# A change to a kernel

A Trainium2 kernel in raw Bass. Each change is traced through the code before it is run; then its result is given, and at the end why.

## The reference

~~~python
import numpy as np
import jax
import jax.numpy as jnp
def _softmax(x, axis=-1):
    return jax.nn.softmax(x, axis=axis)
def _gelu(x):
    return jax.nn.gelu(x, approximate=True)
def _silu(x):
    return jax.nn.silu(x)
def _sigmoid(x):
    return jax.nn.sigmoid(x)
def _layernorm(x, axis=-1, eps=1e-05):
    m = jnp.mean(x, axis=axis, keepdims=True)
    v = jnp.var(x, axis=axis, keepdims=True)
    return (x - m) / jnp.sqrt(v + eps)
def _scatter_add(tgt, idx, src, axis=0):
    return tgt.at[idx].add(src)
def _segment_sum(src, seg, n):
    return jax.ops.segment_sum(src, seg, n)
kernel_name = 'mk_rec_standalone_d1_rec_r8_c248be'
def setup_inputs(seed: int=0):
    np.random.seed(seed)
    _w = jnp.asarray
    def _rec_inputs():
        import jax
        import jax.numpy as jnp
        _rk = jax.random.key(seed)
        r_feature = -0.0002422 + 0.999987 * jax.random.normal(jax.random.fold_in(_rk, 1), (512, 200, 64), jnp.float32)
        return r_feature
    r_feature = _rec_inputs()
    def _L0_rec_setup():
        import jax, jax.numpy as jnp
        import numpy as np
        B, F, E = (256, 200, 64)
        key = jax.random.key(seed)
        k1, k2 = jax.random.split(key)
        feature = jax.random.normal(k1, (B, F, E), dtype=jnp.float32)
        weight = 0.01 * jax.random.normal(k2, (F, E, E), dtype=jnp.float32)
        return {'feature': feature, 'weight': weight}
    _L0_rec_all = _L0_rec_setup()
    _L0_rec_in = {k: v for k, v in _L0_rec_all.items() if k in ('weight',)}
    del _L0_rec_all
    return {'r_feature': r_feature, 'L0_rec_weight': _L0_rec_in['weight']}
def reference(r_feature, L0_rec_weight):
    import jax
    import jax.numpy as jnp
    def _L0_rec_ref(feature, weight):
        import jax, jax.numpy as jnp
        import numpy as np
        B, F, E = (256, 200, 64)
        bilinear = jnp.einsum('bie,ied->bid', feature, weight)
        out = jnp.einsum('bid,bjd->bij', bilinear, feature)
        return out
    y = _L0_rec_ref(r_feature, L0_rec_weight)
    return y
_drawn_inputs = setup_inputs
def setup_inputs(seed=0):
    import zlib
    import numpy as np
    out = dict(_drawn_inputs(seed))
    spreads = {}
    factors = {}
    for name, (base, spread) in spreads.items():
        noise = np.random.default_rng([zlib.crc32(name.encode()), seed]).standard_normal(out[name].shape)
        drawn = base * np.exp(spread * noise) if base else spread * noise
        out[name] = jnp.asarray(drawn.astype(out[name].dtype))
    for name, factor in factors.items():
        out[name] = (out[name] * factor).astype(out[name].dtype)
    return out
~~~

## The kernel

This version passes the check below.

~~~python
import concourse.bass as bass
from concourse import mybir
F32 = mybir.dt.float32
BATCH, FIELDS, EMB = 512, 200, 64
GROUPS = 4
HALVES = 2
QUADS = BATCH // GROUPS // 4
HALF_SAMPLES = 2 * QUADS
CHUNK, CHUNKS = 64, 3
TAIL, TAIL_FIRST, TAIL_TILE = 8, 192, 32
PART = FIELDS // 2
PIECES = 4
PIECE_QUADS = QUADS // PIECES
X_STRIPS = 2
X_LOADS = PIECES * X_STRIPS
PART1_AFTER = (1, 2, 3, 4, 5, 6, 7, 7)
BANK = 512
BANK_PAIRS = 4
BANK_FIELDS = BANK // HALF_SAMPLES
MIX_FIELDS = 2 * BANK_FIELDS
MIX_UNITS = CHUNK // MIX_FIELDS
TILES = QUADS // 4
MIX_AFTER = (1, 3, 5, 6)
TAIL_MIX_AFTER = 6
LAST_WAITED = MIX_AFTER[(PART - CHUNK) // MIX_FIELDS]
TAIL_CHUNK = [1] * (GROUPS - 1) + [CHUNKS - 1]
TAIL_AFTER = [(2, 4)] * (GROUPS - 1) + [(5, 7)]
SLOTS = 6
WARM_UPS = 8
STRIPS = 2
STRIP_STORES = STRIPS * 16
W_OWN = FIELDS // 2
OWN_FIELDS = MIX_FIELDS // 2
W_CUTS = [OWN_FIELDS * n for n in range(MIX_UNITS)] + [CHUNK // 2, CHUNK, W_OWN]
def own_index(field):
    unit, r = divmod(field, MIX_FIELDS)
    own = min(MIX_FIELDS, FIELDS - unit * MIX_FIELDS) // 2
    return r // own, unit * OWN_FIELDS + r % own
def half_rows(h):
    return slice(h * EMB, (h + 1) * EMB)
def next_chunk(g, c):
    return (g, c + 1) if c + 1 < CHUNKS else (g + 1, 0)
def walk(score, tail, mix, tail_mix):
    n = 0
    for m in range(MIX_UNITS):
        mix(n, 0, 0, m)
        n += 1
    for g in range(GROUPS):
        for c in range(CHUNKS):
            for t in range(TILES):
                for u in range(2):
                    score(n, g, c, t, u)
                    n += 1
                if c == TAIL_CHUNK[g] and t in TAIL_AFTER[g]:
                    tail(n, g, TAIL_AFTER[g].index(t))
                    n += 1
                to, chunk = next_chunk(g, c)
                if t in MIX_AFTER and to < GROUPS:
                    mix(n, to, chunk, MIX_AFTER.index(t))
                    n += 1
                if c == 0 and t == TAIL_MIX_AFTER:
                    tail_mix(n, g)
                    n += 1
def count_copies():
    copies, readers, number, tiles = [], [], {}, []
    def add(n, act, dve, banks, *key):
        a, d = copies[-1] if copies else (0, 0)
        copies.append((a + act, d + dve))
        readers.append(banks)
        number[key] = n
    def score(n, g, c, t, u):
        add(n, u == 0, u == 1, ((u,), (u,)), "score", g, c, t, u)
        if u == 1:
            tiles.append(("score", g, c, t))
    def tail(n, g, e):
        add(n, e == 0, e == 1, ((e,), (e,)), "tail", g, e)
        if e == 1:
            tiles.append(("tail", g))
    def mix(n, g, c, m):
        add(n, 1 if m % 2 == 0 else 2, 2 if m % 2 == 0 else 1, ((m % 2,), (1 - m % 2,)), "mix", g, c, m)
    def tail_mix(n, g):
        add(n, 1, 1, ((0, 1), ()), "tail_mix", g)
    walk(score, tail, mix, tail_mix)
    return copies, readers, number, tiles
COPIES, READERS, NUMBER, OUT_TILES = count_copies()
TILE_OF = {tile: k for k, tile in enumerate(OUT_TILES)}
def build(nc, x, weight, out, out_tail):
    sb = lambda name, shape: nc.alloc_sbuf_tensor(name, shape, F32)
    w_sb = sb("w_sb", [128, 2, W_OWN, EMB])
    x_sb = sb("x_sb", [128, 3, QUADS, PART, 2])
    mixed = sb("mixed", [128, 2, QUADS, CHUNK, 2])
    tails = sb("tails", [128, QUADS, 2 * TAIL_TILE // (2 * TAIL), HALVES, TAIL])
    tile = sb("tile", [128, SLOTS, 2, HALVES, 2 * FIELDS])
    psum = nc.alloc_psum_tensor("psum", [128, 2 * BANK_PAIRS, BANK], F32)
    sem = nc.alloc_semaphore
    zeroed = sem("zeroed")
    w_loaded = [sem(f"w_loaded{n}") for n in range(len(W_CUTS) - 1)]
    w_crossed = [sem("w_crossed_act"), sem("w_crossed_dve"), sem("w_crossed_pool")]
    part0_loaded = [sem(f"part0_loaded{b}") for b in range(2)]
    part1_loaded = [sem(f"part1_loaded{p}") for p in range(PIECES)]
    unit_ready = sem("unit_ready")
    copied = [sem("copied_act"), sem("copied_dve")]
    slot_out = [sem(f"slot_out{s}") for s in range(SLOTS)]
    def x_piece(n):
        p, i = divmod(n, X_STRIPS)
        return p, slice(i, None, X_STRIPS), slice(p * PIECE_QUADS, (p + 1) * PIECE_QUADS)
    def load_part0(eng, g, n):
        p, strip, quads = x_piece(n)
        eng.dma_start(x_sb[strip, 2 * (g % 2), quads], x[g, 0, strip, quads]).then_inc(part0_loaded[g % 2], 16)
    def load_part1(eng, g, n):
        p, strip, quads = x_piece(n)
        eng.dma_start(x_sb[strip, 1, quads], x[g, 1, strip, quads]).then_inc(part1_loaded[p], 16)
    with nc.Block() as block:
        @block.sync
        def _(sp):
            def load_w(n):
                own = slice(W_CUTS[n], W_CUTS[n + 1])
                sp.dma_start(w_sb[:, 0, own, :], weight[:, own, :]).then_inc(w_loaded[n], 16)
            load_w(0)
            for n in range(X_LOADS):
                load_part0(sp, 0, n)
            for n in range(1, MIX_UNITS):
                load_w(n)
            for n in range(X_LOADS):
                load_part1(sp, 0, n)
            for n in range(MIX_UNITS, len(W_CUTS) - 1):
                load_w(n)
            for k, (kind, g, *rest) in enumerate(OUT_TILES):
                to = out_tail[g] if kind == "tail" else out[g, rest[0], rest[1]]
                for e in range(2):
                    n = NUMBER[("tail", g, e) if kind == "tail" else ("score", g, *rest, e)]
                    sp.wait_ge(copied[e], COPIES[n][e])
                    if k == len(OUT_TILES) - 1:
                        sp.dma_start(to[:, e], tile[:, k % SLOTS, e]).then_inc(slot_out[k % SLOTS], 16)
                if k < len(OUT_TILES) - 1:
                    for i in range(STRIPS):
                        sp.dma_start(to[i::STRIPS], tile[i::STRIPS, k % SLOTS]).then_inc(slot_out[k % SLOTS], 16)
                if kind == "score" and g + 1 < GROUPS:
                    c, t = rest
                    if c == 0:
                        load_part0(sp, g + 1, t)
                    if c == CHUNKS - 1:
                        for n in range(X_LOADS):
                            if PART1_AFTER[n] == t:
                                load_part1(sp, g + 1, n)
            for s in range(SLOTS):
                sp.wait_ge(slot_out[s], STRIP_STORES * len(range(s, len(OUT_TILES), SLOTS)))
        @block.gpsimd
        def _(pool):
            nc.gpsimd.memset(tails[:], 0.0).then_inc(zeroed, 1)
            done = 0
            units = list(range(MIX_UNITS, CHUNKS * MIX_UNITS))
            for unit in units[:MIX_UNITS] + [CHUNKS * MIX_UNITS] + units[MIX_UNITS:]:
                own = slice(unit * OWN_FIELDS, min((unit + 1) * OWN_FIELDS, W_OWN))
                pool.wait_ge(w_loaded[MIX_UNITS if unit < 2 * MIX_UNITS else MIX_UNITS + 1], 16)
                for h in range(HALVES):
                    if done:
                        pool.wait_ge(w_crossed[2], done)
                    nc.gpsimd.tensor_copy(w_sb[half_rows(h), 1, own, :], w_sb[half_rows(1 - h), 0, own, :]).then_inc(
                        w_crossed[2], 1)
                    done += 1
        @block.tensor
        def _(pe):
            def wait_bank(n, b):
                old = n - BANK_PAIRS
                if old >= 0:
                    for e in READERS[old][b]:
                        if b == 0 or e not in READERS[old][0]:
                            pe.wait_ge(copied[e], COPIES[old][e])
            def wait_copies(n):
                for e in range(2):
                    pe.wait_ge(copied[e], COPIES[n][e])
            def wait_part0(g):
                pe.wait_ge(part0_loaded[g % 2], 16 * X_LOADS * (g // 2 + 1))
            def wait_part1(g, p):
                pe.wait_ge(part1_loaded[p], 16 * X_STRIPS * (g + 1))
            def w_field(h, field):
                own, place = own_index(field)
                return w_sb[half_rows(h), 0 if own == h else 1, place, :]
            def x_field(g, h, field):
                part = 1 if field >= PART else 2 * (g % 2)
                return x_sb[half_rows(h), part, :, field % PART, :]
            def x_sample(g, h, quad, pair):
                return x_sb[half_rows(h), g % 2:g % 2 + 2, quad, :, pair]
            def mix(n, g, c, m):
                first = c * CHUNK + m * MIX_FIELDS
                if c == 0 and m == 0:
                    wait_part0(g)
                if g == 0 and c == 0:
                    pe.wait_ge(w_loaded[m], 16)
                    for e in range(2):
                        pe.wait_ge(w_crossed[e], m + 1)
                elif g == 0:
                    pe.wait_ge(w_crossed[2], 2 * ((c - 1) * MIX_UNITS + m + 1 + (c > 1)))
                if first <= PART < first + MIX_FIELDS:
                    for p in range(4 * LAST_WAITED // PIECE_QUADS + 1, PIECES):
                        wait_part1(g, p)
                bank = n % BANK_PAIRS * 2
                for r in range(BANK_FIELDS):
                    for swap in range(2):
                        field = first + swap * BANK_FIELDS + r
                        if r == 0:
                            wait_bank(n, swap)
                        for h in range(HALVES):
                            last = nc.tensor.matmul(
                                psum[half_rows(h ^ swap), bank + swap, r * HALF_SAMPLES:(r + 1) * HALF_SAMPLES],
                                w_field(h, field), x_field(g, h, field), start=True, stop=True)
                last.then_inc(unit_ready, 1)
            def warm_up():
                pe.wait_ge(zeroed, 1)
                zeros = tails[:, 0:8].rearrange("p q b h r -> p (q b h r)")
                for _ in range(WARM_UPS):
                    nc.tensor.matmul(psum[:, 2 * BANK_PAIRS - 1, :], zeros[:, 0:128], zeros, start=True, stop=True)
            def tail_mix(n, g):
                wait_bank(n, 0)
                if g == 0:
                    pe.wait_ge(w_crossed[2], 2 * (MIX_UNITS + 1))
                for r in range(TAIL):
                    for h in range(HALVES):
                        last = nc.tensor.matmul(
                            psum[half_rows(h), n % BANK_PAIRS * 2, r * HALF_SAMPLES:(r + 1) * HALF_SAMPLES],
                            w_field(h, TAIL_FIRST + r), x_field(g, h, TAIL_FIRST + r),
                            start=True, stop=True)
                last.then_inc(unit_ready, 1)
            def score(n, g, c, t, u):
                if t == 0 and u == 0:
                    wait_copies(NUMBER["mix", g, c, MIX_UNITS - 1])
                if c == 0 and u == 0 and t <= LAST_WAITED and 4 * t % PIECE_QUADS == 0:
                    wait_part1(g, 4 * t // PIECE_QUADS)
                for a in range(2):
                    quad = 4 * t + 2 * u + a
                    for pair in range(2):
                        for h in range(HALVES):
                            if a == 0 and pair == 0:
                                wait_bank(n, h)
                            last = nc.tensor.matmul(
                                psum[half_rows(pair), n % BANK_PAIRS * 2 + h, a * FIELDS:(a + 1) * FIELDS],
                                mixed[half_rows(h), (CHUNKS * g + c) % 2, quad, :, pair],
                                x_sample(g, h, quad, pair), start=True, stop=True)
                last.then_inc(unit_ready, 1)
            def tail(n, g, e):
                if e == 0:
                    pe.wait_ge(zeroed, 1)
                    wait_copies(NUMBER["tail_mix", g])
                for half_unit in range(2):
                    wait_bank(n, half_unit)
                    for piece in range(2):
                        for pair in range(2):
                            for column in range(4):
                                quad = 16 * e + 8 * half_unit + 4 * piece + column
                                weights = tails[:, quad].rearrange("p b h r -> p (b h r)")
                                last = nc.tensor.matmul(
                                    psum[column * TAIL_TILE:(column + 1) * TAIL_TILE,
                                         n % BANK_PAIRS * 2 + half_unit, piece * FIELDS:(piece + 1) * FIELDS],
                                    weights[:, pair * TAIL_TILE:(pair + 1) * TAIL_TILE],
                                    x_sb[:, g % 2:g % 2 + 2, quad, :, pair], start=pair == 0, stop=pair == 1)
                last.then_inc(unit_ready, 1)
            warm_up()
            walk(score, tail, mix, tail_mix)
        def copies(eng, copy, engine):
            def copy_tile(n, k):
                if k >= SLOTS:
                    eng.wait_ge(slot_out[k % SLOTS], STRIP_STORES * (k // SLOTS))
                bank = n % BANK_PAIRS * 2
                copy(tile[:, k % SLOTS, engine], psum[:, bank:bank + 2, 0:2 * FIELDS]).then_inc(copied[engine], 1)
            def score(n, g, c, t, u):
                if u == engine:
                    eng.wait_ge(unit_ready, n + 1)
                    copy_tile(n, TILE_OF["score", g, c, t])
            def tail(n, g, e):
                if e == engine:
                    eng.wait_ge(unit_ready, n + 1)
                    copy_tile(n, TILE_OF["tail", g])
            def mix(n, g, c, m):
                eng.wait_ge(unit_ready, n + 1)
                swap = (m + engine) % 2
                source = psum[:, n % BANK_PAIRS * 2 + swap, :].rearrange(
                    "p (r q s) -> p q r s", r=BANK_FIELDS, q=QUADS)
                first = m * MIX_FIELDS + swap * BANK_FIELDS
                to = mixed[:, (CHUNKS * g + c) % 2, :, first:first + BANK_FIELDS, :]
                if swap:
                    for h in range(HALVES):
                        copy(to[half_rows(h)], source[half_rows(1 - h)]).then_inc(copied[engine], 1)
                else:
                    copy(to, source).then_inc(copied[engine], 1)
            def tail_mix(n, g):
                eng.wait_ge(unit_ready, n + 1)
                eng.wait_ge(zeroed, 1)
                source = psum[half_rows(engine), n % BANK_PAIRS * 2, :].rearrange(
                    "p (r q b) -> p q b r", r=TAIL, q=QUADS)
                copy(tails[half_rows(engine), :, 0:4:3, engine, :], source).then_inc(copied[engine], 1)
            for n in range(MIX_UNITS):
                own = slice(n * OWN_FIELDS, (n + 1) * OWN_FIELDS)
                eng.wait_ge(w_loaded[n], 16)
                copy(w_sb[half_rows(engine), 1, own, :], w_sb[half_rows(1 - engine), 0, own, :]).then_inc(
                    w_crossed[engine], 1)
            walk(score, tail, mix, tail_mix)
        @block.scalar
        def _(act):
            copies(act, nc.scalar.copy, 0)
        @block.vector
        def _(dve):
            copies(dve, nc.vector.tensor_copy, 1)
def kernel(r_feature, L0_rec_weight):
    import numpy as np
    import concourse.bacc as bacc
    from concourse.bass_utils import run_bass_kernel_spmd
    x = np.asarray(r_feature).reshape(GROUPS, HALVES, QUADS, 2, 2, PART, EMB)
    x = np.ascontiguousarray(x.transpose(0, 4, 1, 6, 2, 5, 3)).reshape(GROUPS, 2, HALVES * EMB, QUADS, PART, 2)
    w = np.empty((HALVES, EMB, W_OWN, EMB), np.float32)
    for field in range(FIELDS):
        own, place = own_index(field)
        w[own, :, place] = np.asarray(L0_rec_weight)[field]
    w = w.reshape(HALVES * EMB, W_OWN, EMB)
    nc = bacc.Bacc("TRN2", target_bir_lowering=False, num_devices=1)
    args = [nc.dram_tensor("x_dram", x.shape, F32, kind="ExternalInput").ap(),
            nc.dram_tensor("w_dram", w.shape, F32, kind="ExternalInput").ap()]
    shapes = {"out_dram": (GROUPS, CHUNKS, TILES, 128, 2, HALVES, 2 * FIELDS),
              "out_tail_dram": (GROUPS, 128, 2, HALVES, 2 * FIELDS)}
    args += [nc.dram_tensor(n, s, F32, kind="ExternalOutput").ap() for n, s in shapes.items()]
    build(nc, *args)
    r = run_bass_kernel_spmd(nc, [{"x_dram": x, "w_dram": w}], core_ids=[0]).results[0]
    rows = r["out_dram"].reshape(GROUPS, CHUNKS, TILES, 2, CHUNK, 2, HALVES, 2, FIELDS)
    rows = rows.transpose(0, 6, 2, 5, 7, 3, 1, 4, 8).reshape(GROUPS, HALVES, HALF_SAMPLES, TAIL_FIRST, FIELDS)
    tail = r["out_tail_dram"].reshape(GROUPS, 4, 2, HALVES, TAIL, 2, 2, 2, FIELDS)
    tail = tail.transpose(0, 3, 5, 6, 7, 1, 2, 4, 8).reshape(GROUPS, HALVES, HALF_SAMPLES, TAIL, FIELDS)
    whole = np.concatenate([rows, tail], axis=3)
    whole[1::2] = np.concatenate([whole[1::2, ..., PART:], whole[1::2, ..., :PART]], axis=-1)
    return whole.reshape(BATCH, FIELDS, FIELDS)
~~~

## The check

Each version is built for the chip and then run in the instruction-level simulator with its race detector on. The run must end, and the outputs must be finite and agree with the reference within bounds. A version can fail by a data race, a semaphore race, a deadlock, NaN or inf, wrong values, a read of memory that it has not written, or a refusal by the build. The simulator fills memory that was never written with NaN and refuses most reads of bytes that still belong to an earlier tile.

## Change 1, to the kernel above

~~~diff
--- before.py
+++ after.py
@@ -26,7 +26,9 @@
 TAIL_CHUNK = [1] * (GROUPS - 1) + [CHUNKS - 1]
 TAIL_AFTER = [(2, 4)] * (GROUPS - 1) + [(5, 7)]
 SLOTS = 6
-WARM_UPS = 8
+LONG_WARM_UPS, SHORT_WARM_UPS = 10, 60
+DIAGONALS = 2
+DIAGONAL_SLOT = 3
 STRIPS = 2
 STRIP_STORES = STRIPS * 16
 W_OWN = FIELDS // 2
@@ -40,6 +42,8 @@
     return slice(h * EMB, (h + 1) * EMB)
 def next_chunk(g, c):
     return (g, c + 1) if c + 1 < CHUNKS else (g + 1, 0)
+def is_diagonal(g, c, m):
+    return g == 0 and c == 0 and m < DIAGONALS
 def walk(score, tail, mix, tail_mix):
     n = 0
     for m in range(MIX_UNITS):
@@ -77,6 +81,9 @@
         if e == 1:
             tiles.append(("tail", g))
     def mix(n, g, c, m):
+        if is_diagonal(g, c, m):
+            add(n, 1, 1, ((0,), (1,)), "mix", g, c, m)
+            return
         add(n, 1 if m % 2 == 0 else 2, 2 if m % 2 == 0 else 1, ((m % 2,), (1 - m % 2,)), "mix", g, c, m)
     def tail_mix(n, g):
         add(n, 1, 1, ((0, 1), ()), "tail_mix", g)
@@ -91,9 +98,13 @@
     mixed = sb("mixed", [128, 2, QUADS, CHUNK, 2])
     tails = sb("tails", [128, QUADS, 2 * TAIL_TILE // (2 * TAIL), HALVES, TAIL])
     tile = sb("tile", [128, SLOTS, 2, HALVES, 2 * FIELDS])
+    diagonal = tile[:, DIAGONAL_SLOT:SLOTS].rearrange("p s u h c -> p (s u h c)")
+    diagonal = diagonal[:, 0:DIAGONALS * MIX_FIELDS * 2 * EMB].rearrange("p (f c) -> p f c", c=2 * EMB)
     psum = nc.alloc_psum_tensor("psum", [128, 2 * BANK_PAIRS, BANK], F32)
     sem = nc.alloc_semaphore
     zeroed = sem("zeroed")
+    diagonal_zeroed = sem("diagonal_zeroed")
+    on_diagonal = [sem("on_diagonal_act"), sem("on_diagonal_dve")]
     w_loaded = [sem(f"w_loaded{n}") for n in range(len(W_CUTS) - 1)]
     w_crossed = [sem("w_crossed_act"), sem("w_crossed_dve"), sem("w_crossed_pool")]
     part0_loaded = [sem(f"part0_loaded{b}") for b in range(2)]
@@ -116,10 +127,11 @@
             def load_w(n):
                 own = slice(W_CUTS[n], W_CUTS[n + 1])
                 sp.dma_start(w_sb[:, 0, own, :], weight[:, own, :]).then_inc(w_loaded[n], 16)
-            load_w(0)
+            for n in range(DIAGONALS):
+                load_w(n)
             for n in range(X_LOADS):
                 load_part0(sp, 0, n)
-            for n in range(1, MIX_UNITS):
+            for n in range(DIAGONALS, MIX_UNITS):
                 load_w(n)
             for n in range(X_LOADS):
                 load_part1(sp, 0, n)
@@ -148,6 +160,7 @@
         @block.gpsimd
         def _(pool):
             nc.gpsimd.memset(tails[:], 0.0).then_inc(zeroed, 1)
+            nc.gpsimd.memset(diagonal, 0.0).then_inc(diagonal_zeroed, 1)
             done = 0
             units = list(range(MIX_UNITS, CHUNKS * MIX_UNITS))
             for unit in units[:MIX_UNITS] + [CHUNKS * MIX_UNITS] + units[MIX_UNITS:]:
@@ -186,6 +199,17 @@
                 first = c * CHUNK + m * MIX_FIELDS
                 if c == 0 and m == 0:
                     wait_part0(g)
+                if is_diagonal(g, c, m):
+                    for e in range(2):
+                        pe.wait_ge(on_diagonal[e], 2 * (m + 1))
+                    for bank in range(2):
+                        for r in range(BANK_FIELDS):
+                            field = first + bank * BANK_FIELDS + r
+                            last = nc.tensor.matmul(
+                                psum[:, n % BANK_PAIRS * 2 + bank, r * HALF_SAMPLES:(r + 1) * HALF_SAMPLES],
+                                diagonal[:, field, :], x_sb[:, 0, :, field, :], start=True, stop=True)
+                    last.then_inc(unit_ready, 1)
+                    return
                 if g == 0 and c == 0:
                     pe.wait_ge(w_loaded[m], 16)
                     for e in range(2):
@@ -209,8 +233,12 @@
             def warm_up():
                 pe.wait_ge(zeroed, 1)
                 zeros = tails[:, 0:8].rearrange("p q b h r -> p (q b h r)")
-                for _ in range(WARM_UPS):
-                    nc.tensor.matmul(psum[:, 2 * BANK_PAIRS - 1, :], zeros[:, 0:128], zeros, start=True, stop=True)
+                bank = 2 * BANK_PAIRS - 1
+                for _ in range(LONG_WARM_UPS):
+                    nc.tensor.matmul(psum[:, bank, :], zeros[:, 0:128], zeros, start=True, stop=True)
+                for k in range(SHORT_WARM_UPS):
+                    rows = zeros[half_rows(0), 0:EMB]
+                    nc.tensor.matmul(psum[half_rows(k % 2), bank, 0:EMB], rows, rows, start=True, stop=True)
             def tail_mix(n, g):
                 wait_bank(n, 0)
                 if g == 0:
@@ -273,6 +301,12 @@
                     copy_tile(n, TILE_OF["tail", g])
             def mix(n, g, c, m):
                 eng.wait_ge(unit_ready, n + 1)
+                if is_diagonal(g, c, m):
+                    first = m * MIX_FIELDS + engine * BANK_FIELDS
+                    source = psum[:, n % BANK_PAIRS * 2 + engine, :].rearrange(
+                        "p (r q s) -> p q r s", r=BANK_FIELDS, q=QUADS)
+                    copy(mixed[:, 0, :, first:first + BANK_FIELDS, :], source).then_inc(copied[engine], 1)
+                    return
                 swap = (m + engine) % 2
                 source = psum[:, n % BANK_PAIRS * 2 + swap, :].rearrange(
                     "p (r q s) -> p q r s", r=BANK_FIELDS, q=QUADS)
@@ -292,6 +326,13 @@
             for n in range(MIX_UNITS):
                 own = slice(n * OWN_FIELDS, (n + 1) * OWN_FIELDS)
                 eng.wait_ge(w_loaded[n], 16)
+                if n < DIAGONALS:
+                    block = slice(engine * EMB, (engine + 1) * EMB)
+                    eng.wait_ge(diagonal_zeroed, 1)
+                    for of in range(HALVES):
+                        fields = slice(n * MIX_FIELDS + of * OWN_FIELDS, n * MIX_FIELDS + (of + 1) * OWN_FIELDS)
+                        copy(diagonal[half_rows(engine), fields, block], w_sb[half_rows(of), 0, own, :]).then_inc(
+                            on_diagonal[engine], 1)
                 copy(w_sb[half_rows(engine), 1, own, :], w_sb[half_rows(1 - engine), 0, own, :]).then_inc(
                     w_crossed[engine], 1)
             walk(score, tail, mix, tail_mix)
~~~

### Trace

1. The hunks, in order.
   - Constants: `WARM_UPS` becomes `LONG_WARM_UPS, SHORT_WARM_UPS = 10, 60`; `DIAGONALS = 2` and `DIAGONAL_SLOT = 3` appear.
   - `is_diagonal` is true for g=0, c=0, m=0 and 1.
   - `count_copies` gives those units one copy per engine and readers `((0,), (1,))`.
   - `diagonal` is a view over `tile` slots 3 to 5; semaphores `diagonal_zeroed` and `on_diagonal[2]` are added.
   - SP loads w pieces 0 and 1 before x, then 2 and 3.
   - Pool zeroes `diagonal`.
   - PE `mix` gains a diagonal branch; `warm_up` gains 60 short matmuls in bank 7.
   - The copy engines' `mix` gains a branch, and the preamble fills `diagonal`.

2. Shape of the view. `HALF_SAMPLES` is 64, so `BANK_FIELDS` is 512/64 = 8, `MIX_FIELDS` 16, `MIX_UNITS` 4, `OWN_FIELDS` 8. A slot holds 2·2·400 = 1600 floats; slots 3 to 5 hold 4800. `0:DIAGONALS * MIX_FIELDS * 2 * EMB` is 0:4096, so it covers slots 3, 4 and 896 floats of slot 5. The merged dims have strides 1600, 800, 400, 1 and full extents, so they flatten; the split gives [128, 32, 128]. No SBUF is added.

3. Does `diagonal` hold the right weights? For n=1, `own` is 8:16. With `of=0` the fields are 16:24, read from rows 0–63; with `of=1` they are 24:32, read from rows 64–127. `own_index(16)` is (0, 8) and `own_index(24)` is (1, 8), which match. ACT writes rows 0–63, columns 0:64; DVE writes rows 64–127, columns 64:128. Shapes are [64, 8, 64] on both sides. The other two column blocks come from the memset. All 32 fields are covered, so no byte that PE reads is unwritten.

4. Order of those writes. Pool's `memset(diagonal, 0.0).then_inc(diagonal_zeroed, 1)` is waited on by each engine before its first copy, and `w_loaded[n]` ≥ 16 comes before the reads of both halves of `w_sb`. Each `on_diagonal[engine]` has one incrementing engine, twice per unit: 2 after n=0, 4 after n=1. PE waits `2 * (m + 1)`, so 2 then 4, on both. ACT and DVE are strict FIFO by the Trainium skill's TensorE page, so the counts name the first copies. Ordered.

5. The PE branch at n=0 and n=1. `wait_part0(0)` runs at m=0, before the branch. Weights are `diagonal[:, field, :]`, 128×128; the moving operand `x_sb[:, 0, :, field, :]` is [128, 32, 2], 64 columns; the output is 64 columns at r·64, up to 512, in banks 0/1 or 2/3. Both operands are SBUF, the output PSUM, one bank. Row block h of the result is w[field].T times half h of x, plus zeros times the other half's finite values. That is right for both halves, with no crossing. `wait_bank` is skipped; for n=0 and 1, `old` is negative, so nothing is lost.

6. The copy out. ACT takes bank 0 into `mixed[:, 0, :, first:first+8]`, DVE bank 1 with `first` 8 higher; PE put fields `first + bank * 8 + r` in those banks. The fields agree, and the two engines touch different banks. `unit_ready` is incremented on the last matmul of the unit, and the skill's TensorE page says matmuls complete in program order.

7. Counts. COPIES run (1,1), (2,2), then m=2 adds (1,2) for (3,4), m=3 adds (2,1) for (5,5). The engines issue: n=0 one each; n=1 one each; n=2 ACT unswapped one, DVE swapped two; n=3 reversed. These agree. `score` n=4 waits for 5 and 5, which includes the copies of n=0 and 1; `wait_bank(4, 0)` asks `copied[0]` ≥ 1 and `wait_bank(4, 1)` asks `copied[1]` ≥ 1, both already satisfied.

8. Can an output tile overwrite `diagonal` too early? `copy_tile` with k=3 has no `slot_out` wait, since 3 < 6. Its tile is score (0,0,3): units are 4, 5 for t=0, 6, 7 for t=1, mix 8, 9, 10 for t=2, so 11 and 12. ACT waits `unit_ready` ≥ 12 and DVE ≥ 13. PE's units 0 and 1 were then complete, and PE had waited for both engines' fills, which had waited for the memset. So ACT's full-partition write also follows DVE's fill of rows 64–127. Slots 4 and 5 come later still. The aliasing closes through `unit_ready`.

9. The early return drops `pe.wait_ge(w_loaded[m], 16)` and the `w_crossed` waits for m=0 and 1. Who orders the later reads? At g=1, c=0, m=0, `w_field` reads both slots of `w_sb` at places 0 to 7, and the waits exist only under `g == 0`. PE waits `w_crossed[e]` ≥ 3 at m=2 and ≥ 4 at m=3, which covers crossings 0 and 1 by queue order. The DMA of slot 0 was waited on by ACT and DVE before their increments of `on_diagonal`, so PE is behind it transitively. The same chain holds for m=1. Closed.

10. Warm-ups. `zeros` has 8·64 = 512 columns. The short form has K=64 on rows 0–63, M=64, output on partitions 0–63 or 64–127, 64 columns of bank 7. Do they break the row-tile rule of the PSUM page? All short ones use row tile 0, and column tiles may share a bank. Bank 7 is next written by mix n=3, partly from row tile 64, but units 0 to 2 lie between on the same in-order PE. Each uses start=True; nobody reads the zeros, as n=3 covers all 512 columns on both halves before its copies. `tails` is written by tail_mix only after a later `unit_ready`.

11. Progress and names. SP's loads of w and of group 0's x have no waits before them; Pool's memsets have none. ACT and DVE need `w_loaded[0..3]` and `diagonal_zeroed`, all produced unconditionally; PE needs those and x. No cycle. The local `block` in `copies` is a slice local to that function, and the decorators use the one in `build`.

12. Weighing. The riskiest new access is the tile write into slots 3 to 5 over `diagonal`, closed by `eng.wait_ge(unit_ready, n + 1)` with n=11 or 12. The second is the g=1 read of `w_sb` without a direct wait, closed by `w_crossed` ≥ 3 and the `on_diagonal` chain. No fault was found; the forecast is a pass, with a small residue for the mixed tile shapes in bank 7.

Verdict before the run: it passes the check (chance of passing: 91 in 100).

### Result

The version failed with a data race.

~~~text
PsumBankConflict: PSUM bank conflict (core 0): PE WRITE(psum) and the earlier PE WRITE(psum) both use PSUM bank 7, partitions 0-31, and nothing orders them: the earlier instruction is PE instruction #69 and engine PE is only synchronized with PE instructions through #0. PSUM collision: two Tensor Engine matmuls from different row tiles (stationary operands at SBUF partitions 0 and 64, tiling mode 64x64) write the same PSUM bank quadrant (partitions 0-63 and 0-63) without ordering. The PE array runs different row tiles of one tiling mode concurrently; on trn2 this is NRT error 1004 (PSUM_COLLISION) at 4 or more fp32 columns per matmul and silently wrong sums at 1-2 columns.
Prior Instruction I-647 :  PE Matmult out=[dt.float32@psum_set+3584:[[4096, 64], [1, 64]]] in=[dt.float32@tails_set:[[2048, 64], [1, 64]], dt.float32@tails_set:[[2048, 64], [1, 64]]] start_tensor_calc=True stop_tensor_calc=True tile_size=(64, 64) tile_position=(0, 0) 
Current Instruction I-727 :  PE Matmult out=[dt.float32@psum_set+3584:[[4096, 64], [1, 64]]] in=[dt.float32@x_sb_set+1228912:[[19200, 64], [200, 32], [1, 2]], dt.float32@w_sb_set+820736:[[12800, 64], [1, 64]]] start_tensor_calc=True stop_tensor_calc=True tile_size=(64, 64) tile_position=(64, 0) 
~~~

## Trying a fix

The message pairs two matmuls writing partitions 0-63 of bank 7. The prior one, I-647, is a short warm-up with even `k`: `rows` starts at partition 0, position (0, 0). The current one, I-727, is mix n=3 at r=0, swap=1, h=1: `w_sb_set+820736` is 64·12800 + 24·64, field 56, position (64, 0). Step 10 saw this pair but relied on the in-order PE; queue order does not separate row tiles of one 64x64 mode, and every PE wait up to n=3 is on loads, memsets or fills, none following the warm-ups. The line at fault is `rows = zeros[half_rows(0), 0:EMB]`. A repair needs one row tile per quadrant: n=3 sends h=1 to partitions 0-63 and h=0 to 64-127, so the warm-ups can do likewise without a new wait.

~~~diff
--- before.py
+++ after.py
@@ -238,5 +238,5 @@
                     nc.tensor.matmul(psum[:, bank, :], zeros[:, 0:128], zeros, start=True, stop=True)
                 for k in range(SHORT_WARM_UPS):
-                    rows = zeros[half_rows(0), 0:EMB]
+                    rows = zeros[half_rows(1 - k % 2), 0:EMB]
                     nc.tensor.matmul(psum[half_rows(k % 2), bank, 0:EMB], rows, rows, start=True, stop=True)
             def tail_mix(n, g):
~~~

Even `k` now writes partitions 0-63 from row tile 64, and odd `k` writes 64-127 from row tile 0, as mix n=3 does in bank 7. The long warm-ups use the 128-row mode, and the original kernel already had them followed by n=3. Unit 7 waits for the copies of unit 3. `tails` is zeroed on all partitions, and no count changes. The remaining risk is a fault in the diagonal aliasing that this one hid; its waits appear closed. Chance of passing: 92 in 100.

The patched version passed the check.

The run confirms that giving the short warm-ups the row tile that mix n=3 uses in each quadrant of bank 7 removes the conflict; nothing hidden behind it showed, and the patched version was not run on a chip. It cures the fault without a wait and keeps all 60 short warm-ups. "A repair needs one row tile per quadrant" is too strong: a PE wait on `unit_ready` of unit 0, ahead of mix n=3, would also supply the order, though that version was not run. The list "loads, memsets or fills" leaves out the `w_crossed` waits of units 2 and 3; the crossing copies they count do not follow the warm-ups either.

## Why change 1 failed

The rule is the Trainium skill's PSUM page's: two TensorE writes from different row tiles of one tiling mode into one bank and quadrant need synchronisation from software. Before the change the warm-ups were 128 rows deep, so not another row tile of the 64x64 mode. Harm on a chip is not shown: matmuls start and complete in program order, and 68 of them lie between the two in the message.

The trace in hindsight. Step 10 went wrong. It tested the short warm-ups only against each other ("All short ones use row tile 0"), named the next writer of their bank, and then took "units 0 to 2 lie between on the same in-order PE" for the synchronisation that the PSUM page leaves to software.

The gap was readable in the code: `h ^ swap` gives the output half, and `if old >= 0` skips the bank wait for n=3. Steps 5 and 9 looked at skipped waits only for diagonal units and weights. Step 12 noted "mixed tile shapes in bank 7" as residue but left it untested. The patched version keeps the bank and the queue order and changes only the row tile of the warm-ups with even `k`, which is the item step 10 had in hand. The counts in steps 2, 7 and 8 hold on recount.

To carry over. When warm-up or filler matmuls change from full-array to a smaller tile, find every later TensorE writer of each bank and quadrant they touch that no semaphore orders after them. If one uses another row tile of the same tiling mode, match the row tiles, move the filler to a bank or quadrant without such a writer, or require a semaphore chain or an explicit drain that follows the filler, not TensorE program order alone.
